# A change to a kernel

A Trainium2 kernel in raw Bass. Each change is traced through the code before it is run; then its result is given, and at the end why.

## The inputs

The reference program's inputs, by name, type and shape:

~~~text
x: float32 [1, 128, 256]
ctx_1024: float32 [1, 12544, 256]
L0_xattn_Wqkv: float32 [768, 256]
L0_xattn_Wout: float32 [256, 256]
L0_xattn_b_out: float32 [256]
L0_xattn_Wgate: float32 [256, 256]
L0_xattn_b_gate: float32 [256]
L0_xattn_gamma: float32 [256]
L0_xattn_beta: float32 [256]
L0_attn_wq: float32 [256, 256]
L0_attn_wk: float32 [256, 256]
L0_attn_wv: float32 [256, 256]
L0_attn_wo: float32 [256, 256]
L0_attn_gq: float32 [256]
L0_attn_gk: float32 [256]
L0_attn_gv: float32 [256]
L0_attn_go: float32 [256]
L0_ffn_w1: float32 [1024, 256]
L0_ffn_b1: float32 [1024]
L0_ffn_w2: float32 [256, 1024]
L0_ffn_b2: float32 [256]
~~~

## The kernel

This version passes the check below. Parts that the changes do not touch are left out, as marked.

~~~python
from contextlib import ExitStack
import numpy as np
import concourse.bass as bass
from concourse import mybir
F32 = mybir.dt.float32
F16 = mybir.dt.float16
BF16 = mybir.dt.bfloat16
ALU = mybir.AluOpType
ACT = mybir.ActivationFunctionType
AX_X = mybir.AxisListType.X
RMAX = bass.bass_isa.ReduceOp.max
P = 128
D = 256
C = D // P
H = 16
HD = D // H
# ... lines 17 to 22 left out
VW = 32
HID = 1024
HC = HID // P
RING = 4
X_SCALE = 16.0
W_SCALE = 32.0
S_SCALE = 16.0
LN_EPS = 1e-5
RMS_EPS = 1e-6
ROUND = 12582912.0
NEG = -1e30
M_SCALE = 256.0
SAFE = 36.0
def steps(names):
    names = names.split()
    assert len(names) == len(set(names))
# ... lines 39 to 52 stand in the diff
def halves_swapped(ap):
    return ap.rearrange("p (h u e) -> p h u e", u=2, e=8)[:, :, ::-1, :]
def by_pair(ap):
    return ap.rearrange("p (a n) -> p a n", a=PAIRS)
def over_heads(ap):
    return ap.to_broadcast([P, H, HD])
def perceiver_block(nc, A, out):
    with ExitStack() as ctx:
        def sb(name, shape, dt=F32):
            return ctx.enter_context(nc.sbuf_tensor(name, shape, dt))
        def ps(name, shape, dt=F32):
            return ctx.enter_context(nc.psum_tensor(name, shape, dt))
        def sem(name):
            return ctx.enter_context(nc.semaphore(name))
        ctx_sb = sb("ctx_sb", [P, T, D])
# ... lines 68 to 84 left out
        wgs = sb("wgs", [P, C, 3 * D])
# ... lines 86 to 88 left out
        rows = sb("rows", [P, 7, D])
        idf = sb("idf", [P, P])
        idh = sb("idh", [P, P], F16)
        idb = sb("idb", [P, P], BF16)
# ... lines 93 to 97 left out
        ones = sb("ones", [P, P])
        crow = sb("crow", [P, 3 * D])
# ... lines 100 to 106 left out
        tT = sb("tT", [P, C, P])
        qr = sb("qr", [P, D])
        norms = sb("norms", [P, 3 * H])
        roots = sb("roots", [P, 3 * H])
        kbnd = sb("kbnd", [P, H])
        bnd = sb("bnd", [P, H])
# ... lines 113 to 115 left out
        rden = sb("rden", [P, H])
        junk = sb("junk", [P, D])
        sqs = sb("sqs", [P, 1])
        rms = sb("rms", [P, 1])
        hvar = sb("hvar", [P, 1])
        mx3 = sb("mx3", [P, 3])
        mc3 = sb("mc3", [P, 3])
        ri3 = sb("ri3", [P, 3])
        sc3 = sb("sc3", [P, 3])
        tw = sb("tw", [P, 3])
        smx = sb("smx", [P, H])
        warm = sb("warm", [P, 1])
        al2 = sb("al2", [P, C])
        cmask = sb("cmask", [P, P], BF16)
        wabs = sb("wabs", [P, 4])
        wsc = sb("wsc", [P, 4])
        wsr = sb("wsr", [P, 4])
        alpha1 = sb("alpha1", [P, HC])
# ... lines 134 to 140 left out
        wat = late(8 * D).rearrange("p (w c n) -> p w c n", w=4, c=C)
        w1 = late(C * HID).rearrange("p (c n) -> p c n", c=C)
        w2 = late(HC * D).rearrange("p (c n) -> p c n", c=HC)
        w1n = late(HC * D).rearrange("p (n c) -> p n c", n=HC)
        w2n = late(C * HID).rearrange("p (c n) -> p c n", c=C)
        LATE_TILES = used[0] // D
        watt = late(4 * D).bitcast(BF16).rearrange("p (w c n) -> p w c n", w=4, c=C)
        signs = wat.rearrange("p w c n -> p (w c n)").bitcast(F16)
# ... lines 149 to 155 stand in the diff
        codes = late(3 * D).rearrange("p (w n) -> p w n", w=3)
        codeb = late(3 * P).bitcast(BF16).rearrange("p (w n) -> p w n", w=3)
        codeT = late(3 * P).bitcast(BF16).rearrange("p (w n) -> p w n", w=3)
        qsp = late(2 * D).bitcast(F16).rearrange("p (s h u e) -> p s h u e", s=2, h=H, u=2)
        ksp = late(D).bitcast(F16).rearrange("p (h u e) -> p h u e", h=H, u=2)
        qT = late(2 * D).bitcast(F16).rearrange("p (s n) -> p s n", s=2)
        kT = late(D).bitcast(F16)
        vv = late(H * VW).rearrange("p (h n) -> p h n", h=H)
        l2s = late(D).bitcast(F16).rearrange("p (s n) -> p s n", s=2)
        l2T = late(D).bitcast(F16).rearrange("p (s c q) -> p s c q", s=2, c=C)
        diag = late(2 * P).rearrange("p (c q) -> p c q", c=C)
        osb = late(4 * P)
        att, ae, ez, ae_z, x0, x1, hb, alpha2, x2b = [late(D) for _ in range(9)]
        EARLY_TILE = 64
        used[0] = EARLY_TILE * D
        wkvq = late(3 * C * D).rearrange("p (c n) -> p c n", c=C)
        betab = late(C * P).rearrange("p (c n) -> p c n", c=C)
        sq = late(C * D).rearrange("p (c n) -> p c n", c=C)
        xq, qb, qc, qs, csq, qsq = [late(D) for _ in range(6)]
# ... lines 175 to 184 left out
        psS = [ps(f"psS{i}", [P, 8 * P]) for i in range(2)]
        psO = ps("psO", [P, 4 * P])
        psKV = ps("psKV", [P, 2 * D])
        psKT = ps("psKT", [P, 512])
        psXT = ps("psXT", [P, 512])
        banks = [psS[0][:, 0:512], psS[0][:, 512:1024], psS[1][:, 0:512], psS[1][:, 512:1024]]
        def hid_bank(n):
            return (banks[0:3] + [psO, psKT, psXT])[n % 6][:, 0:P]
# ... lines 193 to 195 left out
        x_in, cols_in, wkv_in, wq_in, id_in, masks_in = [sem(n) for n in ("x_in", "cols_in", "wkv_in", "wq_in", "id_in", "masks_in")]
# ... lines 197 to 207 left out
        dve_s, act_s, pe_s, pool_s = [sem(n) for n in ("dve_s", "act_s", "pe_s", "pool_s")]
# ... lines 209 to 236 left out
        def _(sp):
            cv = A["ctx"].rearrange("(t p) c -> p t c", p=P)
            sp.dma_start(ctx_sb[:, 0:RING, :], cv[:, 0:RING, :]).then_inc(ctx_in, 16)
            sp.dma_start(rope[:, 0:RING], A["rope"][:, 0:RING]).then_inc(rope0_in, 16)
            def exact_maximum():
                with sp.Fori(0, T) as t:
                    sp.wait_ge(gdve_s, gdve(t, ""))
                    sp.dma_start(g_x, A["ctx"][bass.ts(t, P)]).then_inc(gin_s, 16)
                    sp.dma_start(g_k[TROWS:KROWS, :], A["hatk"][bass.ts(t, 1)].rearrange("o r n -> r (o n)")).then_inc(gin_s, 16)
                    sp.dma_start(g_q[TROWS:KROWS, :], A["biasq"][bass.ts(t, 1)].rearrange("o r n -> r (o n)")).then_inc(gin_s, 16)
# ... lines 247 to 262 left out
            def tokens(i):
                sp.wait_ge(ctx_in, i * 16)
                sp.dma_start(ctx_sb[:, bass.ts(i, RING), :], cv[:, bass.ts(i, RING), :]).then_inc(ctx_in, 16)
# ... lines 266 to 280 left out
            sp.dma_start(ctx_sb[:, FULL * RING:T, :], cv[:, FULL * RING:T, :]).then_inc(ctx_in, 16)
# ... lines 282 to 284 left out
            sp.dma_start(w1n, A["w1"].rearrange("(n p) c -> p n c", p=P)).then_inc(nat_in, 16)
            group_tables(FULL - AHEAD + 1)
            sp.dma_start(w2n, A["w2"].rearrange("(c p) n -> p c n", p=P)).then_inc(nat_in, 16)
# ... lines 288 to 292 left out
            sp.dma_start(w2, A["w2T"].rearrange("(c p) n -> p c n", p=P)).then_inc(ffn_in, 16)
# ... lines 294 to 299 left out
        def _(g):
# ... lines 301 to 305 left out
            def rsqrt(name, step, dst=srs, src=sva):
                g.wait_ge(dve_s, dve(step))
                g.tensor_tensor(dst[:], src[:], mhalf[:], ALU.pow).then_inc(pool_s, 1)
# ... lines 309 to 346 left out
            slots(g, slot, before)
            rsqrt("l1_rs", "l1_va")
            rsqrt("h_rs", "rva", rms, hvar)
            rsqrt("y_rs", "yva", rms, hvar)
            rsqrt("l2_rs", "l2_va")
        @block.scalar
        def _(a):
            a.dma_start(xs[:], A["x"][0]).then_inc(x_in, 16)
# ... lines 355 to 376 stand in the diff
                    a.wait_ge(dve_s, dve("qr"))
                    a.activation(qp[:, :, 0:2, :], by_pair(qr[:]).unsqueeze(2).to_broadcast([P, PAIRS, 2, 2 * HD]),
                                 ACT.Copy, scale=S_SCALE * HD ** -0.5).then_inc(act_s, 1)
                    a.activation(qsq, qr[:], ACT.Square).then_inc(act_s, 1)
                    a.wait_ge(dve_s, dve("nq"))
# ... lines 382 to 387 stand in the diff
                    a.wait_ge(kr_s, t + 2)
                    if begun(t - 1):
                        a.wait_ge(kt_ps, t)
                    a.activation(kp[:, b, :, 0::2, :], by_pair(kr[:, b, :]).unsqueeze(2).to_broadcast([P, PAIRS, 2, 2 * HD]),
                                 ACT.Copy).then_inc(khi_s, 1)
                if live(t):
                    exps(t, k, 0)
                if live(t + 3):
# ... lines 396 to 399 left out
                    a.activation(xT[:, b, :, :].rearrange("p j q -> p (j q)"), xtv[:, 0:4 * P], ACT.Copy).then_inc(xt_sb, 1)
                if live(t + 2):
# ... lines 402 to 407 left out
                    a.activation(vt[:, r, :, 0:HD], psKV[:, D:2 * D].rearrange("p (h e) -> p h e", h=H), ACT.Copy,
                                 scale=1.0 / (X_SCALE * W_SCALE)).then_inc(v_s, 1)
                if live(t):
                    exps(t, k, 1)
            def exps(t, k, s):
# ... lines 413 to 417 left out
                a.activation(pr[:, k % 2, s, :], psS[s][:, :], ACT.Exp, bias=nbias[:],
                             scale=1.0 / (S_SCALE * S_SCALE)).then_inc(ex_s[s], 1)
            slots(a, slot, before)
            a.wait_ge(ffn_in, 32)
            a.wait_ge(dve_s, dve("wt0"))
            a.activation(w1s, w1, ACT.Sign).then_inc(act_s, 1)
            a.activation(w2s, w2, ACT.Sign).then_inc(act_s, 1)
            a.wait_ge(dve_s, dve("z"))
            a.activation(ez, ae_z, ACT.Exp, scale=-1.0).then_inc(act_s, 1)
            a.wait_ge(pe_s, pe("codqT"))
            a.activation(codeT[:, 0, :], psXT[:, :].bitcast(BF16)[:, 0:D], ACT.Copy).then_inc(act_s, 1)
            def by_head(ap):
                return ap.rearrange("p (h u e) -> p h u e", h=H, u=1)
# ... lines 431 to 438 stand in the diff
            a.activation(codeT[:, 2, :], psKT[:, :].bitcast(BF16)[:, 0:D], ACT.Copy).then_inc(act_s, 1)
            def quarter_exp(g):
                a.wait_ge(dve_s, dve(f"sub{g}"))
                a.activation(big2[:, 4 * g * P:4 * (g + 1) * P], big[:, 4 * g * P:4 * (g + 1) * P], ACT.Exp,
                             scale=HD ** -0.5).then_inc(act_s, 1)
            def quarter_out(g):
# ... lines 445 to 450 stand in the diff
            quarter_out(0)
            quarter_exp(2)
            quarter_out(1)
            quarter_exp(3)
            quarter_out(2)
            a.wait_ge(dve_s, dve("y"))
            a.activation(junk[:], att, ACT.Square, accum_out=sqs[:]).then_inc(act_s, 1)
            a.activation(warm[:], mhalf[:], ACT.Gelu).then_inc(act_s, 1)
            a.wait_ge(dve_s, dve("l2"))
            a.activation(l2s[:, 0, :], hb, ACT.Copy).then_inc(act_s, 1)
            for n in range(HC):
                a.wait_ge(hid_s, n + 1)
                a.activation(hidT[:, n, :], hid_bank(n), ACT.Gelu, bias=cols[:, 2 * C + n:2 * C + n + 1],
                             scale=alpha1[:, n:n + 1]).then_inc(ge_s, 1)
        @block.tensor
        def _(te):
            def mm(o, l, r, start, stop, **kw):
                return te.matmul(o, l, r, start=start, stop=stop, **kw)
            def turn(name, dst, src, ident):
# ... lines 470 to 502 stand in the diff
                    mm(psXT[:, 0:4], ones[:], wabs[:], True, True).then_inc(pe_s, 1)
            def exact_maximum():
                te.wait_ge(dve_s, dve("flag"))
                with te.If(te.value_load(flag[0:1, 0:1]) > 0):
                    with te.Fori(0, T) as t:
                        te.wait_ge(gdve_s, gdve(t, "lo"))
                        for j in range(4):
# ... lines 510 to 512 left out
                        for n, (j, w) in enumerate(PRODS):
                            ins = mm(psS[0][:, 0:D], g_xT[:, j, :], (kvh, kvl)[w][:, j % 2, 0:D], n == 0, n == 5)
                        ins.then_inc(gpe_s, 1)
                        te.wait_ge(gdve_s, gdve(t, "klo"))
                        for p in range(PAIRS):
                            ins = te.transpose(psS[1][:, :].bitcast(F16)[0:96, p * P:(p + 1) * P], g_kp[:, p].rearrange("p w n -> p (w n)"), idh[:])
                        ins.then_inc(gpe_s, 1)
                        te.wait_ge(gdve_s, gdve(t, "khat"))
                        for h in range(H):
                            ins = mm(psS[h // 8][:, (h % 8) * P:(h % 8 + 1) * P], g_q[0:KROWS, h * P:(h + 1) * P],
# ... lines 523 to 525 left out
                    te.transpose(psO[0:H, 0:P], g_run, idf[:]).then_inc(gpe_s, 1)
                    te.wait_ge(gdve_s, gdve(T, "") + 2)
            def scores(t, k, s, group):
# ... lines 529 to 537 left out
                for p in range(4 * s, 4 * s + 4):
                    ins = mm(psS[s][:, (p % 4) * 2 * P:(p % 4 + 1) * 2 * P], khat[0:KROWS, k, p * P:(p + 1) * P],
# ... lines 540 to 589 left out
            def product(name, o, lT, w, l_ready):
                te.wait_ge(dve_s, dve(l_ready))
                for c in range(C):
                    ins = mm(o, lT[:, c, :], w[:, c, :], c == 0, c == C - 1)
                ins.then_inc(pe_s, 1)
            def heads_back(name, src_ready):
                te.wait_ge(dve_s, dve(src_ready))
                for g in range(4):
                    ins = te.transpose(psS[0][:, g * P:(g + 1) * P], osb[:, g * P:(g + 1) * P], idf[:])
                ins.then_inc(pe_s, 1)
            te.wait_ge(dve_s, dve("ws"))
            heads_back("oT", "osb")
            te.wait_ge(att_in, 32)
            te.wait_ge(dve_s, dve("attc"))
            turn("attT", psXT, att, idf[:])
            product("ae", psKV[:, 0:D], tT, wog[:, 0], "attT")
            te.wait_ge(dve_s, dve("ae"))
            turn("aeT", psXT, ae, idf[:])
            product("z", psKV[:, 0:D], tT, wog[:, 1], "aeT")
            def codes_turned(name, w, dst, ready):
                te.wait_ge(dve_s, dve(ready))
                for c in range(C):
                    ins = te.transpose(dst[:, :].bitcast(BF16)[:, c * P:(c + 1) * P], codeb[:, w, c * P:(c + 1) * P], idb[:])
                ins.then_inc(pe_s, 1)
            def projected(name, w, dst, weights):
                for c in range(C):
                    ins = mm(dst[:, 0:D], codeT[:, w, c * P:(c + 1) * P], watt[:, weights, c, :], c == 0, c == C - 1)
                ins.then_inc(pe_s, 1)
            for g in range(4):
                mm(banks[g].rearrange("p (h n) -> p h n", h=4), idb[:], cmask[:].unsqueeze(1).to_broadcast([P, 4, P]), True, False,
                   skip_group_check=True)
            codes_turned("codqT", 0, psXT, "codq")
            codes_turned("codkT", 1, psO, "codk")
            te.wait_ge(act_s, act("codqT"))
            projected("q3", 0, psKV, 0)
            te.wait_ge(dve_s, dve("codkT"))
            projected("k3", 1, psKT, 1)
            def parts_turned(name, dst, src):
                for g in range(4):
                    ins = te.transpose(dst[:, :].bitcast(F16)[:, g * P:(g + 1) * P], src.rearrange("p h u e -> p (h u e)")[:, g * P:(g + 1) * P], idh[:])
# ... lines 630 to 640 stand in the diff
            for j in range(4):
                r = slice(32 * j, 32 * j + 32)
                for g in range(4):
                    for part in range(2):
                        ins = mm(banks[j][:, g * P:(g + 1) * P], qT[r, part, g * P:(g + 1) * P], kT[r, g * P:(g + 1) * P], False,
                                 part == 1, skip_group_check=True)
                ins.then_inc(pe_s, 1)
            def probs_turned(j):
                te.wait_ge(act_s, act(f"ex{j}"))
                for g in range(4):
                    ins = te.transpose((psO, psKV, psKT, psXT)[j][:, g * P:(g + 1) * P], big2[:, (4 * j + g) * P:(4 * j + g + 1) * P], idf[:])
                ins.then_inc(pe_s, 1)
            def values_and_sums(j):
                for g in range(4):
                    h = 4 * g + j
# ... lines 656 to 661 stand in the diff
            te.wait_ge(act_s, act("vv"))
            te.wait_ge(dve_s, dve("sub1"))
            probs_turned(1)
            te.wait_ge(act_s, act("pT0"))
            values_and_sums(0)
            probs_turned(2)
            te.wait_ge(act_s, act("pT1"))
            values_and_sums(1)
            probs_turned(3)
            te.wait_ge(act_s, act("pT2"))
            values_and_sums(2)
            te.wait_ge(dve_s, dve("pT3"))
            values_and_sums(3).then_inc(pe_s, 1)
            heads_back("oT2", "osb2")
            for c in range(C):
                ins = mm(banks[3][:, c * P:(c + 1) * P], ones[:], diag[:, c, :], True, True)
            ins.then_inc(pe_s, 1)
            codes_turned("ycodT", 0, psXT, "ycod")
            te.wait_ge(dve_s, dve("ycodT"))
            projected("yo", 0, psKV, 3)
            te.wait_ge(act_s, act("l2hi"))
# ... lines 683 to 687 left out
            te.wait_ge(dve_s, dve("l2T"))
            te.wait_ge(act_s, act("sg2"))
            for n in range(HC):
                if n >= 6:
                    te.wait_ge(ge_s, n - 5)
                for c in range(C):
                    for p in range(2):
                        ins = mm(hid_bank(n), w1s[:, c, n * P:(n + 1) * P], l2T[:, p, c, :], c + p == 0, c + p == 2)
# ... lines 696 to 702 left out
        def _(v):
            def tt(o, x, y, op):
                return v.tensor_tensor(o, x, y, op)
            def ts(o, x, s1, s2, op0, op1=ALU.bypass):
                if s2 is None:
                    return v.tensor_scalar(o, x, s1, None, op0)
                return v.tensor_scalar(o, x, s1, s2, op0, op1)
            def magnitude(o, x):
                return v.scalar_tensor_tensor(out=o, in0=x, scalar=-1.0, in1=x, op0=ALU.mult, op1=ALU.max)
            def norm(tag, src):
                v.bn_stats(st[:], src).then_inc(dve_s, 1)
# ... lines 714 to 716 left out
                ts(sva[:], smv[:, 1:2], LN_EPS, None, ALU.add).then_inc(dve_s, 1)
                v.wait_ge(dve_s, dve(tag + "_va"))
            def centred(name, dst, src, root):
                v.wait_ge(pool_s, pool(root))
                ts(dst, src, smv[:, 0:1], srs[:], ALU.subtract, ALU.mult).then_inc(dve_s, 1)
                v.wait_ge(dve_s, dve(name))
            v.memset(ones[:], 1.0).then_inc(dve_s, 1)
            v.wait_ge(dve_s, dve("ones"))
            v.wait_ge(x_in, 16)
            norm("x", xs[:])
            def before(t):
                if t == -5:
                    centred("res", res[:], xs[:], "x_rs")
                    norm("x2", res[:])
                    v.wait_ge(cols_in, 16)
                    for c in range(C):
                        ins = ts(betab[:, c, :], ones[:], cols[:, C + c:C + c + 1], None, ALU.mult)
                    ins.then_inc(dve_s, 1)
                    v.wait_ge(wkv_in, 16)
                    for c in range(C):
                        ins = ts(wgs[:, c, 0:2 * D], wkvq[:, c, 0:2 * D], cols[:, c:c + 1], W_SCALE, ALU.mult, ALU.mult)
                    ins.then_inc(dve_s, 1)
                    v.wait_ge(wq_in, 16)
                    for c in range(C):
                        ins = ts(wgs[:, c, 2 * D:3 * D], wkvq[:, c, 2 * D:3 * D], cols[:, c:c + 1], W_SCALE, ALU.mult, ALU.mult)
                    ins.then_inc(dve_s, 1)
                    centred("xq", xq, res[:], "x2_rs")
                if t == -4:
                    v.wait_ge(act_s, act("kvhi"))
# ... lines 746 to 752 stand in the diff
                    v.wait_ge(dve_s, dve("qb"))
                    v.wait_ge(rope0_in, 16)
                    tt(qc.rearrange("p (h e) -> p h e", h=H), qb.rearrange("p (h e) -> p h e", h=H),
                       over_heads(rope[:, 0:1, 0:HD]), ALU.mult).then_inc(dve_s, 1)
                if t == -2:
                    v.wait_ge(dve_s, dve("qc"))
                    v.wait_ge(pool_s, pool("qs"))
                    tt(qr[:], qc, qs, ALU.add).then_inc(dve_s, 1)
                    v.wait_ge(act_s, act("qhi"))
                    v.scalar_tensor_tensor(out=qp[:, :, 2, :], in0=by_pair(qr[:]), scalar=S_SCALE * HD ** -0.5, in1=qp[:, :, 0, :],
                                           op0=ALU.mult, op1=ALU.subtract).then_inc(dve_s, 1)
                    v.wait_ge(pe_s, pe("bnd"))
                    v.tensor_reduce(norms[:, H:2 * H], psS[1][:, 0:D].rearrange("p (h e) -> p h e", h=H), AX_X, ALU.add).then_inc(dve_s, 1)
                    v.wait_ge(act_s, act("csq"))
                    v.tensor_reduce(norms[:, 2 * H:3 * H], csq.rearrange("p (h e) -> p h e", h=H), AX_X, ALU.add).then_inc(dve_s, 1)
                    v.wait_ge(act_s, act("qsq"))
                    v.tensor_reduce(norms[:, 0:H], qsq.rearrange("p (h e) -> p h e", h=H), AX_X, ALU.add).then_inc(dve_s, 1)
                    ts(ck[:], crow[:, 0:D], S_SCALE, None, ALU.mult).then_inc(dve_s, 1)
                    v.wait_ge(dve_s, dve("ck"))
                if t == -1:
                    v.wait_ge(act_s, act("roots"))
                    v.scalar_tensor_tensor(out=kbnd[:], in0=roots[:, H:2 * H], scalar=D ** 0.5 / W_SCALE, in1=roots[:, 2 * H:3 * H],
                                           op0=ALU.mult, op1=ALU.add).then_inc(dve_s, 1)
                    v.wait_ge(dve_s, dve("kbnd"))
                    tt(bnd[:], kbnd[:], roots[:, 0:H], ALU.mult).then_inc(dve_s, 1)
                    v.wait_ge(dve_s, dve("bnd"))
                    v.tensor_reduce(bmx[:, 0:1], bnd[:], AX_X, ALU.max).then_inc(dve_s, 1)
                    v.wait_ge(pe_s, pe("qT"))
                    v.wait_ge(masks_in, 16)
                    for u in range(2):
                        ins = ts(qhat[0:96, 0, :].rearrange("p (a u q) -> p a u q", u=2, q=P)[:, :, u, :],
# ... lines 784 to 786 left out
                    ts(nbias[:], bmx[:, 1:2], -HD ** -0.5, -1.0, ALU.mult, ALU.add).then_inc(dve_s, 1)
                    ts(flag[:], bmx[:, 1:2], SAFE * HD ** 0.5, None, ALU.is_gt).then_inc(dve_s, 1)
# ... lines 789 to 792 left out
                if t == 93:
                    v.tensor_copy(idb[:], idf[:]).then_inc(dve_s, 1)
                    v.tensor_copy(cmask[:], causal).then_inc(dve_s, 1)
# ... lines 796 to 803 left out
                if t == 96:
                    v.wait_ge(nat_in, 32)
                    v.tensor_reduce(alpha1[:, 0:HC // 2], w1n[:, 0:HC // 2, :], AX_X, ALU.add, apply_absolute_value=True).then_inc(dve_s, 1)
                if t == 98:
                    v.wait_ge(pe_s, pe("wsum"))
                    ts(wsc[:], psXT[:, 0:4], 1.0 / (D * D), 1e-5, ALU.mult, ALU.max).then_inc(dve_s, 1)
                    v.wait_ge(dve_s, dve("ws"))
                    v.reciprocal(wsr[:], wsc[:]).then_inc(dve_s, 1)
                    v.wait_ge(dve_s, dve("ws2"))
# ... lines 813 to 816 left out
                    v.wait_ge(dve_s, dve("wt0"))
                    v.tensor_reduce(alpha1[:, HC // 2:HC], w1n[:, HC // 2:HC, :], AX_X, ALU.add, apply_absolute_value=True).then_inc(dve_s, 1)
            def mean_parts(w):
                v.tensor_reduce(wabs[:, w:w + 2], wat[:, w:w + 2].rearrange("p w c n -> p w (c n)"), AX_X, ALU.add,
                                apply_absolute_value=True).then_inc(dve_s, 1)
            def exact_maximum():
# ... lines 823 to 827 left out
                with v.Fori(0, T) as t:
# ... lines 829 to 834 left out
                    ts(g_va, g_mv[:, 1:2], 1 / X_SCALE ** 2, LN_EPS / X_SCALE ** 2, ALU.mult, ALU.add).then_inc(gdve_s, 1)
                    v.wait_ge(gpool_s, t + 1)
                    ts(g_xn, g_x, g_mv[:, 0:1], g_rs, ALU.subtract, ALU.mult).then_inc(gdve_s, 1)
# ... lines 838 to 840 left out
                    tt(g_split[:, 1, :], g_xn, g_split[:, 0, :], ALU.subtract).then_inc(gdve_s, 1)
# ... lines 842 to 844 left out
                    v.scalar_tensor_tensor(out=g_kb, in0=psS[0][:, 0:D], scalar=S_SCALE / (X_SCALE * W_SCALE), in1=ck[:],
                                           op0=ALU.mult, op1=ALU.add).then_inc(gdve_s, 1)
                    v.wait_ge(gdve_s, gdve(t, "kb"))
                    tt(g_kc.rearrange("p (h e) -> p h e", h=H), g_kb.rearrange("p (h e) -> p h e", h=H),
                       over_heads(rope[:, bass.ts(t, 1), 0:HD]), ALU.mult).then_inc(gdve_s, 1)
# ... lines 850 to 853 left out
                    tt(g_kr, g_kc, g_ks, ALU.add).then_inc(gdve_s, 1)
# ... lines 855 to 858 left out
                    tt(g_kp[:, :, 1, :], by_pair(g_kr), g_kp[:, :, 0, :], ALU.subtract).then_inc(gdve_s, 1)
                    v.wait_ge(gpe_s, gpe(t, "kT"))
                    v.tensor_copy(g_k[0:MROW, :], psS[1][:, :].bitcast(F16)[0:MROW, 0:PAIRS * P]).then_inc(gdve_s, 1)
                    v.wait_ge(gpe_s, gpe(t, "sc"))
# ... lines 863 to 865 left out
                    v.wait_ge(gdve_s, gdve(t, "mx1"))
                    tt(g_run, g_run, g_max, ALU.max).then_inc(gdve_s, 1)
                v.memset(nbias[:], 0.0)
                v.wait_ge(gpe_s, gpe(T, "xT"))
                ts(g_row[0:H, :], psO[0:H, 0:P], -1.0 / M_SCALE, None, ALU.mult).then_inc(gdve_s, 1)
                v.wait_ge(mrow_in, 32)
                v.wait_ge(grow_s, 16 * H)
                v.tensor_copy(qhat[MROW:MROW + 1, 1:RING, :],
                              qhat[MROW:MROW + 1, 0:1, :].to_broadcast([1, RING - 1, H * P])).then_inc(gdve_s, 1)
            def slot(t, k, group):
# ... lines 876 to 879 left out
                if live(t + 5):
                    v.wait_ge(rs_s, t + 6)
                    v.tensor_scalar(xn[:, n5, :], ctx_sb[:, tile_of(t + 5), :].rearrange("p o c -> p (o c)"),
                                    mv[:, (k + 5) % RING, 0:1], rs[:, (k + 5) % RING, :], ALU.subtract, ALU.mult).then_inc(xn_s, 1)
                if live(t + 6):
                    v.wait_ge(stats_s, t + 7)
                if live(t + 1):
                    b = (k + 1) % 2
                    v.wait_ge(khi_s, t + 2)
                    v.tensor_tensor(kp[:, b, :, 1, :], by_pair(kr[:, b, :]), kp[:, b, :, 0, :], ALU.subtract).then_inc(klo_s, 1)
                if live(t + 6):
                    v.bn_aggr(mv[:, n6, :], mstat[:, n6, :]).then_inc(mv_s, 1)
                    v.wait_ge(mv_s, t + 7)
                    v.tensor_scalar(va[:, n6, :], mv[:, n6, 1:2], 1 / X_SCALE ** 2, LN_EPS / X_SCALE ** 2,
                                    ALU.mult, ALU.add).then_inc(va_s, 1)
                if live(t + 5):
# ... lines 896 to 900 left out
                    v.tensor_tensor(xsplit[:, n5, 1, :], xn[:, n5, :], xsplit[:, n5, 0, :], ALU.subtract).then_inc(xlo_s, 1)
                if live(t + 2):
# ... lines 903 to 906 left out
                    v.scalar_tensor_tensor(out=kb[:, b, :], in0=psKV[:, 0:D], scalar=S_SCALE / (X_SCALE * W_SCALE),
                                           in1=ck[:], op0=ALU.mult, op1=ALU.add).then_inc(kb_s, 1)
# ... lines 909 to 914 left out
                if live(t + 2):
# ... lines 916 to 925 left out
                    v.tensor_tensor(kr[:, b, :], kc[:, b, :], ks[:, b, :], ALU.add).then_inc(kr_s, 1)
            slots(v, slot, before)
            def weighted(tag_r, tag_a, dst, order):
                o4 = psS[0][:, 0:4 * P].rearrange("p (j g n) -> p j g n", g=4, n=VW)
                if order == 2:
                    o4 = psS[0][:, 0:4 * P].rearrange("p (j g n) -> p g j n", g=4, n=VW)
                d4 = rden[:].rearrange("p (a b n) -> p a b n", a=4, n=1)
                v.reciprocal(d4, o4[:, :, :, HD:HD + 1]).then_inc(dve_s, 1)
                v.wait_ge(dve_s, dve(tag_r))
                tt(dst.rearrange("p (a b e) -> p a b e", a=4, b=4), o4[:, :, :, 0:HD], d4.to_broadcast([P, 4, 4, HD]),
                   ALU.mult).then_inc(dve_s, 1)
# ... lines 937 to 948 stand in the diff
            v.wait_ge(pe_s, pe("ae"))
            tt(ae, psKV[:, 0:D], rows[:, 0, :], ALU.add).then_inc(dve_s, 1)
            v.wait_ge(pe_s, pe("aeT"))
            v.tensor_copy(tT[:].rearrange("p c q -> p (c q)"), psXT[:, 0:D]).then_inc(dve_s, 1)
            tt(ae, ae, res[:], ALU.subtract).then_inc(dve_s, 1)
            v.tensor_tensor(x0, xs[:], res[:], ALU.add).then_inc(dve_s, 1)
            v.tensor_reduce(al2[:, 0:1], w2n[:, 0:1, :], AX_X, ALU.add, apply_absolute_value=True).then_inc(dve_s, 1)
            v.wait_ge(pe_s, pe("z"))
            tt(ae_z, psKV[:, 0:D], rows[:, 1, :], ALU.add).then_inc(dve_s, 1)
            v.wait_ge(act_s, act("ez"))
            ts(ez, ez, 1.0, None, ALU.add).then_inc(dve_s, 1)
            v.wait_ge(dve_s, dve("e1"))
            v.reciprocal(ez, ez).then_inc(dve_s, 1)
            v.wait_ge(dve_s, dve("gate"))
            tt(ae, ae, ez, ALU.mult).then_inc(dve_s, 1)
            v.wait_ge(dve_s, dve("dg"))
            tt(x1, x0, ae, ALU.add).then_inc(dve_s, 1)
            v.wait_ge(dve_s, dve("x1"))
            norm("l1", x1)
            centred("h", hb, x1, "l1_rs")
            v.scalar_tensor_tensor(out=hvar[:], in0=smv[:, 1:2], scalar=srs[:], in1=srs[:], op0=ALU.mult, op1=ALU.mult).then_inc(dve_s, 1)
            v.wait_ge(dve_s, dve("hv"))
# ... lines 971 to 1014 stand in the diff
                m = smx[:, 4 * g:4 * g + 4]
                v.tensor_reduce(m, sg, AX_X, ALU.max).then_inc(dve_s, 1)
# ... lines 1017 to 1040 stand in the diff
            v.wait_ge(dve_s, dve("x2"))
            norm("l2", x1)
            centred("l2", hb, x1, "l2_rs")
            v.wait_ge(act_s, act("l2hi"))
            tt(l2s[:, 1, :], hb, l2s[:, 0, :], ALU.subtract).then_inc(dve_s, 1)
            tt(x2b, x1, rows[:, 2, :], ALU.add).then_inc(dve_s, 1)
            v.wait_ge(pe_s, pe("l2T"))
            v.tensor_copy(l2T.rearrange("p s c q -> p (s c q)"), xtv[:, 0:4 * P]).then_inc(dve_s, 1)
            v.tensor_copy(alpha2, banks[3][:, 0:D]).then_inc(dve_s, 1)
            for n in range(HC):
                v.wait_ge(ge_s, n + 1)
                ts(hids[:, 0, n, :], hidT[:, n, :], X_SCALE, None, ALU.mult).then_inc(hs_s, 1)
                v.wait_ge(hs_s, 2 * n + 1)
                v.scalar_tensor_tensor(out=hids[:, 1, n, :], in0=hidT[:, n, :], scalar=X_SCALE, in1=hids[:, 0, n, :],
                                       op0=ALU.mult, op1=ALU.subtract).then_inc(hs_s, 1)
            v.wait_ge(pe_s, pe("out"))
            tt(junk[:], psKV[:, 0:D], alpha2, ALU.mult).then_inc(dve_s, 1)
            v.wait_ge(dve_s, dve("oa"))
            tt(xs[:], junk[:], x2b, ALU.add).then_inc(dve_s, 1)
# ... lines 1060 to 1087 left out
def kernel(**inputs):
    import concourse.bacc as bacc
    from concourse.bass_utils import run_bass_kernel_spmd
    I = {n: np.asarray(v) for n, v in inputs.items()}
# ... lines 1092 to 1123 left out
    A = {n: nc.dram_tensor(f"in_{n}", v.shape, mybir.dt.from_np(v.dtype), kind="ExternalInput").ap() for n, v in arrays.items()}
# ... lines 1125 to 1128 left out
~~~

## The check

Each version is built for the chip and then run in the instruction-level simulator with its race detector on. The run must end, and the outputs must be finite and agree with the reference within bounds. A version can fail by a data race, a semaphore race, a deadlock, NaN or inf, wrong values, a read of memory that it has not written, or a refusal by the build. The simulator fills memory that was never written with NaN and refuses most reads of bytes that still belong to an earlier tile.

## Change 1, to the kernel above

~~~diff
--- before.py
+++ after.py
@@ -39,14 +39,14 @@
     return lambda name: names.index(name) + 1
 DVE_STEPS = """ones x_st x_mv x_va res x2_st x2_mv x2_va betab wgkv wgq xq kvlo qb qc qr qlo nw nc nq ck
     kbnd bnd bmax qhat nbias flag
-    idb cmask wab0 wab1 al10 ws ws2 wt0 al11 osb wt1
-    rden att attc attT wtern ae aeT dd xr al20 z e1 gate dg x1 l1_st l1_mv l1_va h hv rva u mx mxc rr sc cq ck3 cv codq codk codv tw0 tw
-    codkT al21 q2lo klo kT qbT alpha1 dg0 dg1 mx0 sub0 mx1 sub1 mx2 sub2 mx3 sub3 pT3 osb2 rden2 y yu ymx yva ymxc yrr ysc yc ycod ycodT ytw0 ytw x2
+    idb cmask wab0 wab1 al10 ws ws2 wt0 al11 osb
+    rden att attc attT wt1 wtern ae aeT dd xr al20 z e1 gate dg x1 l1_st l1_mv l1_va h hv rva u mx mxc rr sc cq ck3 codq codk tw0 tw
+    codkT vu vmx k2hi klo q2lo kT qbT vmxc vrr vsc cv codv vtw0 vtw alpha1 mx0 sub0 mx1 sub1 mx2 sub2 mx3 sub3 al21 dg0 dg1 pT3 osb2 rden2 y yu yva ymx ymxc yrr ysc yc ycod ycodT ytw0 ytw x2
     l2_st l2_mv l2_va l2 l2lo x2b l2T alpha2 oa out"""
-ACT_STEPS = """copyt kvhi xqT crow wsq csq qhi qsq roots expt0 sg1 sg2 ez
-    codqT q2hi khi qaT codvT ex0 vv ex1 pT0 ex2 pT1 ex3 pT2 ysq gelt l2hi"""
-PE_STEPS = """xqT crow q bnd qT wsum oT attT ae aeT z
-    codqT codkT q3 k3 qaT qbT kT codvT sc0 sc1 sc2 sc3 v3 pT0 pT1 pT2 pT3 o2 oT2 alpha2 ycodT yo l2T out"""
+ACT_STEPS = """copyt kvhi xqT crowq wsq crowk csq qhi qsq roots expt0 crowv sg1 sg2 ez
+    codqT q2hi qaT codvT ex0 vv ex1 pT0 ex2 pT1 ex3 pT2 ysq gelt l2hi"""
+PE_STEPS = """crowq xqT q crowk bnd crowv qT wsum oT attT ae aeT z
+    codqT codkT q3 k3 qaT kT qbT sc0 sc1 sc2 sc3 codvT v3 pT0 pT1 pT2 pT3 o2 oT2 alpha2 ycodT yo l2T out"""
 POOL_STEPS = "vt0 vt x_rs x2_rs qs bmax l1_rs h_rs y_rs l2_rs"
 PRODS = ((0, 0), (0, 1), (1, 0), (1, 1), (2, 0), (3, 0))
 FIRST, LOOP0, LOOP1, LAST = -6, 4, 92, T + 1
@@ -149,7 +149,7 @@
         w1s = signs[:, 0:C * HID].rearrange("p (c n) -> p c n", c=C)
         w2s = signs[:, C * HID:C * HID + HC * D].rearrange("p (c n) -> p c n", c=HC)
         wround = late(H * P)
-        big, big2, bigT = w1n.rearrange("p n c -> p (n c)"), w2n.rearrange("p c n -> p (c n)"), wround
+        big, big2, bigT = w1n.rearrange("p n c -> p (n c)"), w2.rearrange("p c n -> p (c n)"), wround
         hidT = late(HC * P).rearrange("p (c q) -> p c q", c=HC)
         hids = wround[:, 0:HC * P].bitcast(F16).rearrange("p (s c q) -> p s c q", s=2, c=HC)
         u = late(3 * D).rearrange("p (w n) -> p w n", w=3)
@@ -355,22 +355,23 @@
             a.dma_start(cols[:], A["cols"]).then_inc(cols_in, 16)
             a.dma_start(wkvq[:, :, 0:2 * D], A["wkvT"].rearrange("(c p) n -> p c n", p=P)).then_inc(wkv_in, 16)
             a.dma_start(wkvq[:, :, 2 * D:3 * D], A["wqT"].rearrange("(c p) n -> p c n", p=P)).then_inc(wq_in, 16)
+            a.wait_ge(dve_s, dve("ones"))
+            a.activation(warm[:], ones[:, 0:1], ACT.Copy).then_inc(act_s, 1)
             a.dma_start(idf[:], A["idf"]).then_inc(id_in, 16)
             a.dma_start(idh[:], A["idh"]).then_inc(id_in, 16)
             a.dma_start(masks[:], A["masks"]).then_inc(masks_in, 16)
             a.dma_start(khat[MROW:MROW + 1].rearrange("p r n -> p (r n)"), A["mk"]).then_inc(mrow_in, 16)
             a.dma_start(qhat[MROW:MROW + 1].rearrange("p r n -> p (r n)"), A["mq"]).then_inc(mrow_in, 16)
             a.dma_start(rows[:].rearrange("p w n -> p (w n)"), A["rows"].partition_broadcast(P)).then_inc(rows_in, 16)
-            a.wait_ge(dve_s, dve("ones"))
-            a.activation(warm[:], ones[:, 0:1], ACT.Copy).then_inc(act_s, 1)
             a.wait_ge(dve_s, dve("wgkv"))
             a.activation(kvh[:], wgs[:, :, 0:2 * D], ACT.Copy).then_inc(act_s, 1)
             a.wait_ge(pe_s, pe("xqT"))
             a.activation(tT[:].rearrange("p c q -> p (c q)"), psS[1][:, 0:D], ACT.Copy).then_inc(act_s, 1)
-            a.wait_ge(pe_s, pe("crow"))
-            a.activation(crow[:], psS[0][:, 0:3 * D], ACT.Copy).then_inc(act_s, 1)
+            a.activation(crow[:, 2 * D:3 * D], psS[0][:, 2 * D:3 * D], ACT.Copy).then_inc(act_s, 1)
             a.activation(sq, wgs[:, :, 0:D], ACT.Square).then_inc(act_s, 1)
-            a.wait_ge(act_s, act("crow"))
+            a.wait_ge(pe_s, pe("crowk"))
+            a.activation(crow[:, 0:D], psS[0][:, 0:D], ACT.Copy).then_inc(act_s, 1)
+            a.wait_ge(act_s, act("crowk"))
             a.activation(csq, crow[:, 0:D], ACT.Square).then_inc(act_s, 1)
             def before(t):
                 if t == -2:
@@ -382,6 +383,9 @@
                     a.activation(roots[:], norms[:], ACT.Sqrt).then_inc(act_s, 1)
                     a.wait_ge(act_s, act("copyt"))
                     a.activation(warm[:], ones[:, 0:1], ACT.Exp).then_inc(act_s, 1)
+                if t == -1:
+                    a.wait_ge(pe_s, pe("crowv"))
+                    a.activation(crow[:, D:2 * D], psS[0][:, D:2 * D], ACT.Copy).then_inc(act_s, 1)
             def slot(t, k, group):
                 if live(t + 1):
                     b = (k + 1) % 2
@@ -431,8 +435,6 @@
             a.wait_ge(dve_s, dve("tw"))
             a.wait_ge(pe_s, pe("q3"))
             a.activation(qsp[:, 0], by_head(psKV[:, 0:D]).to_broadcast([P, H, 2, HD]), ACT.Copy, scale=tw[:, 0:1]).then_inc(act_s, 1)
-            a.wait_ge(pe_s, pe("k3"))
-            a.activation(ksp[:, :, 0:1, :], by_head(psKT[:, 0:D]), ACT.Copy, scale=tw[:, 1:2]).then_inc(act_s, 1)
             a.wait_ge(pe_s, pe("qaT"))
             a.activation(qT[:, 0, :], psO[:, :].bitcast(F16)[:, 0:4 * P], ACT.Copy).then_inc(act_s, 1)
             a.wait_ge(pe_s, pe("codvT"))
@@ -445,6 +447,7 @@
                 a.wait_ge(pe_s, pe(f"pT{g}"))
                 a.activation(bigT[:, 4 * g * P:4 * (g + 1) * P], (psO, psKV, psKT, psXT)[g][:, :], ACT.Copy).then_inc(act_s, 1)
             quarter_exp(0)
+            a.wait_ge(dve_s, dve("vtw"))
             a.wait_ge(pe_s, pe("v3"))
             a.activation(vv[:, :, 0:HD], psKT[:, 0:D].rearrange("p (h e) -> p h e", h=H), ACT.Copy, scale=tw[:, 2:3]).then_inc(act_s, 1)
             quarter_exp(1)
@@ -470,33 +473,38 @@
                 for c in range(C):
                     ins = te.transpose(dst[:, c * P:(c + 1) * P], src[:, c * P:(c + 1) * P], ident)
                 ins.then_inc(pe_s, 1)
+            def beta_through(name, part):
+                n = slice(part * D, (part + 1) * D)
+                for c in range(C):
+                    ins = mm(psS[0][:, n], betab[:, c, :], wkvq[:, c, n], c == 0, c == C - 1)
+                ins.then_inc(pe_s, 1)
             te.wait_ge(dve_s, dve("betab"))
-            te.wait_ge(wkv_in, 16)
-            for c in range(C):
-                mm(psS[0][:, 0:2 * D], betab[:, c, :], wkvq[:, c, 0:2 * D], c == 0, c == C - 1)
+            te.wait_ge(wq_in, 16)
+            beta_through("crowq", 2)
             te.wait_ge(id_in, 32)
             te.wait_ge(dve_s, dve("xq"))
             turn("xqT", psS[1], xq, idf[:])
-            te.wait_ge(wq_in, 16)
+            te.wait_ge(act_s, act("xqT"))
             for c in range(C):
-                ins = mm(psS[0][:, 2 * D:3 * D], betab[:, c, :], wkvq[:, c, 2 * D:3 * D], c == 0, c == C - 1)
+                ins = mm(psS[1][:, 2 * D:3 * D], tT[:, c, :], wgs[:, c, 2 * D:3 * D], c == 0, c == C - 1)
             ins.then_inc(pe_s, 1)
             def before(t):
                 if t == -3:
-                    te.wait_ge(act_s, act("xqT"))
-                    for c in range(C):
-                        ins = mm(psS[1][:, 2 * D:3 * D], tT[:, c, :], wgs[:, c, 2 * D:3 * D], c == 0, c == C - 1)
-                    ins.then_inc(pe_s, 1)
+                    te.wait_ge(wkv_in, 16)
+                    beta_through("crowk", 0)
                     te.wait_ge(act_s, act("wsq"))
                     for c in range(C):
                         ins = mm(psS[1][:, 0:D], ones[:], sq[:, c, :], c == 0, c == C - 1)
                     ins.then_inc(pe_s, 1)
                 if t == -2:
+                    te.wait_ge(act_s, act("crowk"))
+                    beta_through("crowv", 1)
                     te.wait_ge(dve_s, dve("qlo"))
                     for p in range(PAIRS):
                         ins = te.transpose(psO[:, :].bitcast(F16)[0:96, p * P:(p + 1) * P], qp[:, p].rearrange("p w n -> p (w n)"), idh[:])
                     ins.then_inc(pe_s, 1)
                 if t == 0:
+                    te.wait_ge(act_s, act("crowv"))
                     exact_maximum()
                 if t == T - 1:
                     te.wait_ge(dve_s, dve("wab1"))
@@ -630,11 +638,10 @@
                 ins.then_inc(pe_s, 1)
             te.wait_ge(act_s, act("q2hi"))
             parts_turned("qaT", psO, qsp[:, 0])
+            te.wait_ge(dve_s, dve("klo"))
+            parts_turned("kT", psXT, ksp)
             te.wait_ge(dve_s, dve("q2lo"))
             parts_turned("qbT", psKV, qsp[:, 1])
-            te.wait_ge(dve_s, dve("klo"))
-            parts_turned("kT", psXT, ksp)
-            codes_turned("codvT", 2, psKT, "klo")
             te.wait_ge(dve_s, dve("kT"))
             te.wait_ge(act_s, act("qaT"))
             te.wait_ge(dve_s, dve("qbT"))
@@ -656,6 +663,7 @@
                     ins = mm(banks[1][32 * g:32 * g + VW, j * P:(j + 1) * P], vv[:, h, :], bigT[:, (4 * j + g) * P:(4 * j + g + 1) * P],
                              j == 0, True, skip_group_check=True)
                 return ins
+            codes_turned("codvT", 2, psKT, "codv")
             te.wait_ge(act_s, act("codvT"))
             projected("v3", 2, psKT, 2)
             probs_turned(0)
@@ -746,7 +754,7 @@
                     v.wait_ge(dve_s, dve("wgkv"))
                     tt(kvl[:], wgs[:, :, 0:2 * D], kvh[:], ALU.subtract).then_inc(dve_s, 1)
                 if t == -3:
-                    v.wait_ge(act_s, act("crow"))
+                    v.wait_ge(act_s, act("crowq"))
                     v.wait_ge(pe_s, pe("q"))
                     v.scalar_tensor_tensor(out=qb, in0=psS[1][:, 2 * D:3 * D], scalar=1.0 / W_SCALE, in1=crow[:, 2 * D:3 * D],
                                            op0=ALU.mult, op1=ALU.add).then_inc(dve_s, 1)
@@ -937,12 +945,12 @@
                 v.wait_ge(dve_s, dve(tag_a))
             v.wait_ge(pv_s[1], T)
             v.tensor_copy(osb, psO[:, :]).then_inc(dve_s, 1)
-            ts(wround, wround, -1.0, ROUND, ALU.max, ALU.add).then_inc(dve_s, 1)
             v.wait_ge(pe_s, pe("oT"))
             weighted("rden", "att", att, 1)
             tt(att, att, crow[:, D:2 * D], ALU.add).then_inc(dve_s, 1)
             v.wait_ge(pe_s, pe("attT"))
             v.tensor_copy(tT[:].rearrange("p c q -> p (c q)"), psXT[:, 0:D]).then_inc(dve_s, 1)
+            ts(wround, wround, -1.0, ROUND, ALU.max, ALU.add).then_inc(dve_s, 1)
             v.wait_ge(dve_s, dve("wt1"))
             ts(watt.rearrange("p w c n -> p (w c n)"), wround, -ROUND, None, ALU.add).then_inc(dve_s, 1)
             v.wait_ge(rows_in, 16)
@@ -971,44 +979,57 @@
             ts(hvar[:], hvar[:], RMS_EPS, None, ALU.add).then_inc(dve_s, 1)
             v.wait_ge(dve_s, dve("rva"))
             def gained(tag, n, src, gains):
-                tt(u[:, 0:n, :], src.unsqueeze(1).to_broadcast([P, n, D]), gains, ALU.mult).then_inc(dve_s, 1)
+                tt(u[:, n, :], src.unsqueeze(1).to_broadcast([P, n.stop - n.start, D]), gains, ALU.mult).then_inc(dve_s, 1)
+            def largest(tag, n):
                 v.wait_ge(dve_s, dve(tag + "u"))
-                v.tensor_reduce(mx3[:, 0:n], u[:, 0:n, :], AX_X, ALU.max, apply_absolute_value=True).then_inc(dve_s, 1)
+                v.tensor_reduce(mx3[:, n], u[:, n, :], AX_X, ALU.max, apply_absolute_value=True).then_inc(dve_s, 1)
             def code_scales(tag, n, root):
                 v.wait_ge(pool_s, pool(root))
                 v.wait_ge(dve_s, dve(tag + "mx"))
-                ts(mc3[:, 0:n], mx3[:, 0:n], rms[:], 1e-5, ALU.mult, ALU.max).then_inc(dve_s, 1)
+                ts(mc3[:, n], mx3[:, n], rms[:], 1e-5, ALU.mult, ALU.max).then_inc(dve_s, 1)
                 v.wait_ge(dve_s, dve(tag + "mxc"))
-                v.reciprocal(ri3[:, 0:n], mc3[:, 0:n]).then_inc(dve_s, 1)
+                v.reciprocal(ri3[:, n], mc3[:, n]).then_inc(dve_s, 1)
                 v.wait_ge(dve_s, dve(tag + "rr"))
-                ts(sc3[:, 0:n], ri3[:, 0:n], rms[:], 127.0, ALU.mult, ALU.mult).then_inc(dve_s, 1)
+                ts(sc3[:, n], ri3[:, n], rms[:], 127.0, ALU.mult, ALU.mult).then_inc(dve_s, 1)
                 v.wait_ge(dve_s, dve(tag + "sc"))
-            gained("", 3, hb, rows[:, 3:6, :])
-            code_scales("", 3, "h_rs")
-            for w in range(3):
+            def product_scales(tag, n, weights):
+                ts(tw[:, n], mc3[:, n], 1.0 / 127, None, ALU.mult).then_inc(dve_s, 1)
+                v.wait_ge(dve_s, dve(tag + "tw0"))
+                v.tensor_tensor(tw[:, n], tw[:, n], wsc[:, weights], ALU.mult).then_inc(dve_s, 1)
+            QK, V_ = slice(0, 2), slice(2, 3)
+            gained("", QK, hb, rows[:, 3:5, :])
+            largest("", QK)
+            code_scales("", QK, "h_rs")
+            for w in range(2):
                 ts(codes[:, w, :], u[:, w, :], sc3[:, w:w + 1], ROUND, ALU.mult, ALU.add).then_inc(dve_s, 1)
-            for w in range(3):
-                v.wait_ge(dve_s, dve(("cq", "ck3", "cv")[w]))
+            for w in range(2):
+                v.wait_ge(dve_s, dve(("cq", "ck3")[w]))
                 ts(codeb[:, w, :], codes[:, w, :], -ROUND, None, ALU.add).then_inc(dve_s, 1)
-            ts(tw[:], mc3[:], 1.0 / 127, None, ALU.mult).then_inc(dve_s, 1)
-            v.wait_ge(dve_s, dve("tw0"))
-            v.tensor_tensor(tw[:], tw[:], wsc[:, 0:3], ALU.mult).then_inc(dve_s, 1)
+            product_scales("", QK, QK)
             v.wait_ge(pe_s, pe("codkT"))
             v.tensor_copy(codeT[:, 1, :], psO[:, :].bitcast(BF16)[:, 0:D]).then_inc(dve_s, 1)
-            v.tensor_reduce(al2[:, 1:2], w2n[:, 1:2, :], AX_X, ALU.add, apply_absolute_value=True).then_inc(dve_s, 1)
+            gained("v", V_, hb, rows[:, 5:6, :])
+            largest("v", V_)
             v.wait_ge(dve_s, dve("tw"))
+            v.wait_ge(pe_s, pe("k3"))
+            k3 = psKT[:, 0:D].rearrange("p (h u e) -> p h u e", h=H, u=1)
+            ts(ksp[:, :, 0:1, :], k3, tw[:, 1:2], None, ALU.mult).then_inc(dve_s, 1)
+            v.wait_ge(dve_s, dve("k2hi"))
+            v.scalar_tensor_tensor(out=ksp[:, :, 1:2, :], in0=k3, scalar=tw[:, 1:2], in1=ksp[:, :, 0:1, :],
+                                   op0=ALU.mult, op1=ALU.subtract).then_inc(dve_s, 1)
             v.wait_ge(act_s, act("q2hi"))
             v.scalar_tensor_tensor(out=qsp[:, 1, :, 0:1, :], in0=psKV[:, 0:D].rearrange("p (h u e) -> p h u e", h=H, u=1),
                                    scalar=tw[:, 0:1], in1=qsp[:, 0, :, 0:1, :], op0=ALU.mult, op1=ALU.subtract).then_inc(dve_s, 1)
-            v.wait_ge(act_s, act("khi"))
-            v.scalar_tensor_tensor(out=ksp[:, :, 1:2, :], in0=psKT[:, 0:D].rearrange("p (h u e) -> p h u e", h=H, u=1),
-                                   scalar=tw[:, 1:2], in1=ksp[:, :, 0:1, :], op0=ALU.mult, op1=ALU.subtract).then_inc(dve_s, 1)
             v.wait_ge(pe_s, pe("kT"))
             v.tensor_copy(kT, xtv[:, 0:4 * P]).then_inc(dve_s, 1)
+            v.wait_ge(pe_s, pe("qbT"))
             v.tensor_copy(qT[:, 1, :], psKV[:, :].bitcast(F16)[:, 0:4 * P]).then_inc(dve_s, 1)
+            code_scales("v", V_, "h_rs")
+            ts(codes[:, 2, :], u[:, 2, :], sc3[:, 2:3], ROUND, ALU.mult, ALU.add).then_inc(dve_s, 1)
+            v.wait_ge(dve_s, dve("cv"))
+            ts(codeb[:, 2, :], codes[:, 2, :], -ROUND, None, ALU.add).then_inc(dve_s, 1)
+            product_scales("v", V_, V_)
             ts(alpha1[:], alpha1[:], 1.0 / D, None, ALU.mult).then_inc(dve_s, 1)
-            for c in range(C):
-                ts(diag[:, c, :], idf[:], al2[:, c:c + 1], 1.0 / (HID * X_SCALE), ALU.mult, ALU.mult).then_inc(dve_s, 1)
             for g in range(4):
                 v.wait_ge(pe_s, pe(f"sc{g}"))
                 sg = banks[g].rearrange("p (h n) -> p h n", h=4)
@@ -1017,24 +1038,28 @@
                 v.wait_ge(dve_s, dve(f"mx{g}"))
                 tt(big[:, 4 * g * P:4 * (g + 1) * P].rearrange("p (h n) -> p h n", h=4), sg, m.unsqueeze(2).to_broadcast([P, 4, P]),
                    ALU.subtract).then_inc(dve_s, 1)
+            v.tensor_reduce(al2[:, 1:2], w2n[:, 1:2, :], AX_X, ALU.add, apply_absolute_value=True).then_inc(dve_s, 1)
+            v.wait_ge(dve_s, dve("al21"))
+            for c in range(C):
+                ts(diag[:, c, :], idf[:], al2[:, c:c + 1], 1.0 / (HID * X_SCALE), ALU.mult, ALU.mult).then_inc(dve_s, 1)
             v.wait_ge(pe_s, pe("pT3"))
             v.tensor_copy(bigT[:, 12 * P:16 * P], psXT[:, :]).then_inc(dve_s, 1)
             v.wait_ge(pe_s, pe("o2"))
             v.tensor_copy(osb, banks[1]).then_inc(dve_s, 1)
             v.wait_ge(pe_s, pe("oT2"))
             weighted("rden2", "y", att, 2)
-            gained("y", 1, att, rows[:, 6:7, :])
+            Y = slice(0, 1)
+            gained("y", Y, att, rows[:, 6:7, :])
             v.wait_ge(act_s, act("ysq"))
             ts(hvar[:], sqs[:], 1.0 / D, RMS_EPS, ALU.mult, ALU.add).then_inc(dve_s, 1)
-            code_scales("y", 1, "y_rs")
+            largest("y", Y)
+            code_scales("y", Y, "y_rs")
             ts(codes[:, 0, :], u[:, 0, :], sc3[:, 0:1], ROUND, ALU.mult, ALU.add).then_inc(dve_s, 1)
             v.wait_ge(dve_s, dve("yc"))
             ts(codeb[:, 0, :], codes[:, 0, :], -ROUND, None, ALU.add).then_inc(dve_s, 1)
             v.wait_ge(pe_s, pe("ycodT"))
             v.tensor_copy(codeT[:, 0, :], psXT[:, :].bitcast(BF16)[:, 0:D]).then_inc(dve_s, 1)
-            ts(tw[:, 0:1], mc3[:, 0:1], 1.0 / 127, None, ALU.mult).then_inc(dve_s, 1)
-            v.wait_ge(dve_s, dve("ytw0"))
-            v.tensor_tensor(tw[:, 0:1], tw[:, 0:1], wsc[:, 3:4], ALU.mult).then_inc(dve_s, 1)
+            product_scales("y", Y, slice(3, 4))
             v.wait_ge(dve_s, dve("ytw"))
             v.wait_ge(pe_s, pe("yo"))
             v.scalar_tensor_tensor(out=x1, in0=psKV[:, 0:D], scalar=tw[:, 0:1], in1=x1, op0=ALU.mult, op1=ALU.add).then_inc(dve_s, 1)
~~~

### Trace

1. The hunks, in order.
- Step lists: `wt1` moves after `attT`; `cv codv` become a `v…` family; `crow` splits into `crowq/crowk/crowv`; ACT loses `khi`; `al21 dg0 dg1` move after `sub3`; `codvT` moves after `sc3`; `kT` now precedes `qbT`.
- `big2` aliases `w2`, not `w2n`.
- ACT head: `copyt` before the later DMAs; three `crow` copies out of `psS[0]`; `crowv` at t=-1.
- ACT tail: the `khi` copy is gone; `vv` gains a wait on `vtw`.
- PE head: `beta_through` into `psS[0]`; `q` moves ahead of the slots; `crowk` at t=-3, `crowv` at t=-2, a wait at t=0.
- PE tail: `kT`/`qbT` swapped; `codvT` later.
- DVE: `qb` waits for `crowq`; `wt1` moved; scales take slices (`u, mx3, mc3, ri3, sc3, tw`); `ksp` hi and lo on DVE; V codes after `qbT`; `al21`/`diag` moved.

2. DVE numbering. The semaphore values are list positions, so the issue order must equal the list. From `osb` the code gives: rden att attc, attT, wt1, wtern, ae, aeT, dd, xr, al20, z, e1, gate, dg, x1, three for `norm`, h, hv, rva, u, mx, mxc, rr, sc, cq, ck3, codq, codk, tw0, tw, codkT, vu, vmx, k2hi, klo, q2lo, kT, qbT, vmxc, vrr, vsc, cv, codv, vtw0, vtw, alpha1, mx0/sub0 to mx3/sub3, al21, dg0, dg1, pT3, osb2, rden2, y, yu, yva, ymx, ymxc, yrr, ysc, yc, ycod, ycodT, ytw0, ytw, x2. This matches. In particular `yva` is issued between `gained` and `largest`, as the list says.

3. ACT and PE numbering. ACT issues copyt, kvhi, xqT, crowq, wsq, crowk, csq, then qhi qsq roots expt0 at t=-2, crowv at t=-1, and later codqT q2hi qaT codvT ex0 vv ex1: equal to the list. PE issues crowq=1, xqT=2, q=3, crowk=4, bnd=5, crowv=6, qT=7, and later qaT kT qbT sc0..sc3 codvT v3: equal.

4. ACT copies `crowq` with only `a.wait_ge(pe_s, pe("xqT"))` before it. Is that enough? `xqT` is 2 and `crowq` 1, and the Trainium skill's TensorE page states that matmuls start and complete in program order. The value 2 therefore implies that `crowq` has landed. Closed.

5. PSUM in the head. `psS[0]` is 4 KiB, two banks: columns 0:512 are bank 0, 512:1024 bank 1. `crowq` lies in bank 1; `crowk` (0:256) and `crowv` (256:512) share bank 0. Does the `start` of `crowv` harm `crowk`? By the PSUM page it clears bits, not data, in that bank, and `crowk` is a finished group. A collision with ACT's read is excluded by `te.wait_ge(act_s, act("crowk"))` before `beta_through("crowv", 1)`.
In `psS[1]`, `xqT` uses bank 0 of that tensor and `q` bank 1. The later `bnd` write overwrites `xqT` only after `act("xqT")`, waited before `q`. DVE reads `q` in a bank `bnd` does not touch.

6. Operands of the moved matmuls. `crowq` needs `betab` (waited) and `wq_in` 16. `crowk` and `crowv` need `wkv_in` 16, waited at t=-3. `q` needs `wgs[:, :, 2D:3D]`, from `wgq`; `dve("xq")` is a later number and was waited, and `tT` comes from `act("xqT")`. All covered.

7. Can the head deadlock? ACT now blocks ahead of its slots on `crowk`, which PE issues in `before(-3)`. Before that PE needs `betab`, `xq` (DVE t=-5) and `xqT` (ACT, earlier in its stream). The ACT slot branches printed begin at `live(t + 3)`, so slot -3 is the first with ACT work, and PE's slots -6 to -4 have no printed ACT producer they need. DVE at t=-4 needs `kvhi`, at t=-3 `crowq` and `q`; all precede `crowk` in their streams. At t=-2 DVE needs `bnd` and `csq`; PE issues `crowv` after `crowk` and then waits for `qlo`, which needs `qhi`. ACT's `crowv` at t=-1 needs only PE's t=-2. No cycle. The PE slot body is partly left out.

8. `psS[0]` reuse by scores: ACT still reads `crowv` at t=-1, and scores overwrite the bank from t=0. PE has `te.wait_ge(act_s, act("crowv"))` at t==0, before `exact_maximum()`. The visible `exps` are for tile t in slot t. Closed as far as the printed lines show.

9. `betab` and `wkvq` lie over context tiles from `EARLY_TILE = 64` and are now read until t=-2. Could the token DMA into tile 64 arrive first? The call sites that pace `tokens(i)` are left out. `csq` and `qsq` in the same region were already read at t=-2, so a guard had to reach that far. A guard of `nq` alone would not cover PE's `crowv`. One at `flag` would: `qhat` precedes `flag`, DVE waits `pe("qT")`=7 before `qhat`, and 7 implies `crowv`=6. The guard itself is unseen, so this remains a residual risk, not a finding.

10. `crow` readers. `qb` reads columns 2D:3D after `act("crowq")`. `ck` reads 0:D after DVE has waited `csq` and `qsq`, both above `crowk`. `attc` reads D:2D after `pv_s[1]` reaches T, and PE passed the `crowv` wait before any such product. All are written first.

11. `big2` on `w2`. Size: HC·D = 8·256 = 2048 floats; big2 needs 16·128 = 2048. The last printed reader of `w2` is ACT's `sg2`, in the same strict FIFO long before `ex0`, with many cross-engine waits between; `ffn_in` 32 has landed. `w2n` thus survives for the late `al21`, whose result is waited by `v.wait_ge(dve_s, dve("al21"))` before `diag`. PE reads `diag` after `osb2`, which is above `dg1`. Sound.

12. `ksp` on DVE. `k2hi` waits `tw` and `pe("k3")`; `klo` waits `k2hi`. Each takes one PSUM tensor; the fp16 output is in SBUF, and shapes are [P,16,1,16] throughout. PE's `kT` waits `klo`. `psXT` held codqT, read by ACT and waited before `q3`.

13. `qbT` writes `psKV` after `q2lo`, DVE's last reader there; `q2lo` itself waited `act("q2hi")`, ACT's reader. DVE's copy gained `v.wait_ge(pe_s, pe("qbT"))`, which the swap needs. Closed.

14. Late V path. PE `codvT` into `psKT` waits `codv`, above `klo`, the last reader of k3. ACT `codvT` waits for PE's `codvT`; `v3` waits ACT; `vv` waits `vtw` and `v3`. Does ACT's stall hold anything PE needs first? PE reaches `codvT` after sc0..sc3, needing only `kT`, `qbT` and ACT's `qaT`; DVE issues `codv` before it waits on sc0. No cycle. `probs_turned(2)` reuses `psKT` after `act("vv")`.

15. Scales. Slices 0:2, 2:3 and 0:1 give matching widths in `u`, `mx3` and `mc3`. Waits `vu`, `vmx`, `vmxc`, `vrr`, `vsc`, `vtw0` all name steps that exist. `rms` is rewritten only after `yva`, which follows `vsc`. For y, `wsc[:, 3:4]` and `tw[:, 0:1]` agree with before.

16. `wt1` moved: `wround` has no reader between its old and new places, `wtern` still waits for it, and `watt` is complete before `codq`, so before `q3`.

17. Weighing: numbering, waits, banks and shapes all hold. The riskiest new access is PE's late read of the early buffers for `crowv`, together with its bank; the bank is closed by `te.wait_ge(act_s, act("crowv"))` at t==0, while the buffers' overwrite guard is unseen. Should that guard fall short, a data race would come first. The forecast is a pass.

Verdict before the run: it passes the check (chance of passing: 83 in 100).

### Result

The version passed the check.

## Why change 1 passed

A near version failed with a data race:

~~~text
RaceCondition: Single-core race (core 0)
READ(ctx_sb) without proper synchronization with prior op WRITE(ctx_sb) which is Activation instruction #524, but this READ is only synchronized with Activation instructions through #518.
Prior Instruction I-774 : ACT Activation wait:S[dve_s]>=92 out=[dt.float32@ctx_sb_set+10240:[[25088, 128], [1, 512]]] in=[dt.float32@ctx_sb_set+8192:[[25088, 128], [1, 512]], 0, 0.25, 0] func=ActivationFunctionType.Exp  update:S[act_s]++1
[cut]
~~~

From that version to this one:

~~~diff
--- before.py
+++ after.py
@@ -150,5 +150,5 @@
         w2s = signs[:, C * HID:C * HID + HC * D].rearrange("p (c n) -> p c n", c=HC)
         wround = late(H * P)
-        big, big2, bigT = w1n.rearrange("p n c -> p (n c)"), w2n.rearrange("p c n -> p (c n)"), wround
+        big, big2, bigT = w1n.rearrange("p n c -> p (n c)"), w2.rearrange("p c n -> p (c n)"), wround
         hidT = late(HC * P).rearrange("p (c q) -> p c q", c=HC)
         hids = wround[:, 0:HC * P].bitcast(F16).rearrange("p (s c q) -> p s c q", s=2, c=HC)
~~~

The weakest place is the late read of `w2n` by `v.tensor_reduce(al2[:, 1:2], w2n[:, 1:2, :], ...)`. Before the change it stood ahead of `sub0`; every `big2` write waits for a `sub{g}`, so that order protected `w2n` as the buffer of `big2`. The change issues the read after `sub3`, when ACT's exponentials may already be running, and DVE waits on no `ex` step before it.

What keeps it right is `big2` lying on `w2`. The printed code's last reader of `w2` as weights is `a.activation(w2s, w2, ACT.Sign)`, earlier on ACT than `ex0`; `ex0` also waits for `sub0`, which through `sc0` needs PE's wait on `act("qaT")`, a step after `sg2`.

The near version kept `big2` on `w2n`. Its message names an Exp waiting for `dve_s>=92`; counted in `DVE_STEPS`, 92 is `sub2`, so it is `quarter_exp(2)`, writing `big2[:, 1024:1536]`. On `w2n` that is the first half of `w2n[:, 1:2, :]`. The reading instruction is cut off, but `al21` is the only printed read of those bytes that does not wait for `ex2`. The message's #518 fits it: it lies six before #524, as `qaT` lies six ACT steps before `ex2`, and `qaT` is as far as DVE is ordered behind ACT through `sc3`. The deciding rule comes from the code and the message: a read and a write of the same bytes on two engines need a wait that orders them, and between `al21` and `ex2` there was none in either direction. No chip run is shown.

The trace in hindsight. Step 11 decided it: it found `w2` free after `sg2` and concluded "`w2n` thus survives for the late `al21`", the exact line that separates this version from the near one. It did not say that DVE waits on no `ex` step, and step 17 named another access, the reads behind `crowv`, as the riskiest.



Step 9 rested on a left-out guard for `betab` and `wkvq`; steps 7 and 8 rested partly on left-out slot bodies. The pass settles these doubts for the simulated run only.

To carry over. When a read is moved later past the waits that release writers of an aliased buffer, list every alias of that buffer and check that no other engine's write through one can now start before the read.
